# A change to a kernel

A Trainium2 kernel in raw Bass. Each change is traced through the code before it is run; then its result is given, and at the end why.

## The kernel

This version passes the check below. Parts that the changes do not touch are left out, as marked.

~~~python
from contextlib import ExitStack
import concourse.bass as bass
import numpy as np
from concourse import mybir
F32 = mybir.dt.float32
BF16 = mybir.dt.bfloat16
ALU = mybir.AluOpType
ACT = mybir.ActivationFunctionType
AX = mybir.AxisListType
B, S, D = 4, 512, 128
C, KC = 64, 77
HEADS = 16
HID = 512
NT = S // 128
SLOTS = 2
TURNS = B // SLOTS
# ... lines 17 to 22 stand in the diff
def const_table():
    i = np.arange(128)
    f = np.float32
    t = {}
    t["ident"] = np.eye(128, dtype=f)
# ... lines 28 to 44 left out
    t["rest"] = np.tile((S - 1.0 - np.arange(S, dtype=f))[None], (128, 1))
# ... lines 46 to 73 left out
class Steps:
    def __init__(self, sem, table):
        self.sem, self.table, self.n, self.known = sem, table, 0, bool(table)
    def did(self, *name):
        self.n += 1
        if name:
            self.table[name] = self.n
        return self.sem, 1
    def last(self):
        return self.sem, self.n
# ... lines 84 to 86 left out
def program(nc, xT, ctxT, const, packs, l2w, w1, w2, out, tables):
    ctx = ExitStack()
    with ctx:
        def sb(name, shape, dt=F32):
            return ctx.enter_context(nc.sbuf_tensor(name, shape, dt))
        def sem(name):
            return ctx.enter_context(nc.semaphore(name))
        ps = ctx.enter_context(nc.psum_tensor("ps", [128, 8, 512], F32))
        PSB = [ps[:, b, :] for b in range(8)]
        def lin(u):
            return PSB[u]
        def scb(i):
            return PSB[2 + i]
        def aux(u):
            return PSB[6 + u]
        ncst = sum(n for _, n in CONST)
        cst = sb("cst", [128, ncst])
        K, at = {}, 0
# ... lines 105 to 107 left out
        W = {}
# ... lines 109 to 124 left out
        xs = sb("xs", [128, SLOTS, S])
        xn = sb("xn", [128, SLOTS, S])
        sq = sb("sq", [128, SLOTS, S])
        rs = sb("rs", [128, SLOTS, S])
        x1 = sb("x1", [128, SLOTS, S])
        x2 = sb("x2", [128, SLOTS, S])
# ... lines 131 to 135 left out
        part = sb("part", [128, SLOTS, S])
        vx = sb("vx", [KC, SLOTS, 512])
        big = sb("big", [128, HEADS, S])
# ... lines 139 to 145 left out
        pick = sb("pick", [128, 128], BF16)
        bkm = sb("bkm", [128, 4])
        l2e = pt[:].rearrange("p a b -> p (a b)")[:, 0:2 * E2 * 512]
# ... lines 149 to 161 stand in the diff
        tiles_loaded = [sem(f"tiles_loaded{g}") for g in groups]
        gathered = [sem(f"gathered{n}") for n in range(B)]
        gated = sem("gated")
        l2_loaded = sem("l2_loaded")
        turn_ended = sem("turn_ended")
        turn_begins = sem("turn_begins")
        clearing = sem("clearing")
        turn_taken = sem("turn_taken")
        TENSOR = Steps(sem("tensor_steps"), tables[0])
        SCALAR = Steps(sem("scalar_steps"), tables[1])
        VECTOR = Steps(sem("vector_steps"), tables[2])
        POOL = Steps(sem("pool_steps"), tables[3])
        ALL = (TENSOR, SCALAR, VECTOR, POOL)
        block = ctx.enter_context(nc.Block())
        U = range(SLOTS)
# ... lines 177 to 214 left out
        def cplace(kind, u, a=0):
# ... lines 216 to 260 left out
        def cwT(u, e):
            return rs[0:e, u, :]
        def mixed(n):
            return big[:, 8 + 2 * (n % 2):10 + 2 * (n % 2), :].rearrange("p a (e f) -> p (a e) f", e=4)
        def chosen(n):
            return big[:, 12, 128 * (n % 4):128 * (n % 4) + 128]
# ... lines 267 to 273 stand in the diff
        where = table(13, 16).bitcast(mybir.dt.uint32)
# ... lines 275 to 290 stand in the diff
            return xall[:, 512 * b:512 * b + 512]
        def keyed(b):
            return qT[:, 1, b, :]
        def valued(b):
            return big[:, b, :]
        def prods(i, j):
            return big[:, 4 + j, :] if i % 2 == 0 else vt[:, j, :]
        def weighted(j):
# ... lines 299 to 304 stand in the diff
        def small4(a):
            return a.rearrange("p (c j h) -> p c j h", c=4, j=4)
# ... lines 307 to 310 left out
        QKV = [("k", 0), ("q", 0), ("k", 1), ("k", 2), ("k", 3), ("q", 1), ("q", 2), ("q", 3),
# ... lines 312 to 323 left out
        def _(sp):
            sp.dma_start(cst[:], const).then_inc(loaded["const"], 16)
            sp.dma_start(call[:], ctxT).then_inc(loaded["ctx"], 16)
            sp.dma_start(wt["l0"][:], packs["l0"]).then_inc(loaded["l0"], 16)
            sp.dma_start(xall[:], xT).then_inc(loaded["x"], 16)
            for g in ("l3", "l1", "l1f", "l2"):
                sp.dma_start(wt[g][:], packs[g]).then_inc(loaded[g], 16)
            end_turn(sp, None, 1)
            with sp.Fori(0, TURNS) as t:
                sp.wait_ge(*TENSOR["l1f", "AV", 31])
                sp.dma_start(l2e, l2w).then_inc(l2_loaded, 16)
# ... lines 335 to 343 stand in the diff
                sp.dma_start(big[:, 8 + k % 8, :], w1[:, bass.ds(e, 1), :].rearrange("p e f -> p (e f)"))                    .then_inc(w1_loaded[k % 8], 16)
            for k in range(8):
                first_matrix(k)
# ... lines 347 to 361 stand in the diff
            sp.wait_ge(stored, 16 * B)
        @block.gpsimd
        def _(pool):
            def turn(n):
                pool.wait_ge(turn_ended, 4 * n)
                pool.sem_inc(clearing, 1)
                for steps in ALL:
                    pool.sem_clear(steps.sem)
# ... lines 370 to 390 left out
            for i in range(B):
                pool.wait_ge(*VECTOR["l3f qkv", "q", i])
                pool.wait_ge(*VECTOR["l3f qkv", "k", 3])
                if i >= 2:
                    pool.wait_ge(*TENSOR["l3f S", i - 2])
                for j in (2, 3):
                    ins = pool.tensor_tensor(prods(i, j), qT[:, 0, i, :], keyed(j), ALU.mult)
                ins.then_inc(*POOL.did("l3f prod", i))
            pool.wait_ge(*TENSOR["l3f S", 3])
            for k in (3, 5, 15):
                ins = pool.memset(table(k), 0.0)
            ins.then_inc(*POOL.did("moe zeros"))
# ... lines 403 to 416 stand in the diff
            def norm(tag, src, ready, dim=128):
                for u in U:
                    pe.wait_ge(*ready(u))
                    pe.matmul(lin(u), K["centre"], src(u), start=True, stop=True).then_inc(*TENSOR.did(tag, "c", u))
                for u in U:
                    pe.wait_ge(*SCALAR[tag, "sq", u])
                    pe.matmul(aux(u), K["mean"], sq[:, u, :], start=True, stop=True).then_inc(*TENSOR.did(tag, "v", u))
            def cross(tag, dh):
# ... lines 425 to 450 left out
                def turned(u):
                    x = cplace("turned", u)
                    pe.wait_ge(*VECTOR[tag, "cut", u])
                    free(x)
                    for i in range(4):
                        mm = pe.transpose(PSB[cbank(x)].bitcast(BF16)[:, 128 * i:128 * i + 128],
                                          cut[:, i].rearrange("p c r -> p (c r)"), identb[:])
                    mm.then_inc(*TENSOR.did(tag, "turned", u))
# ... lines 459 to 526 left out
            def attend(tag, causal):
# ... lines 528 to 549 left out
                def turned(Q):
                    x = ring_turned(Q)
                    pe.wait_ge(*VECTOR[tag, "cut", Q])
                    free(x)
                    for i in range(4):
                        mm = pe.transpose(rbank(x).bitcast(BF16)[:, 128 * i:128 * i + 128],
                                          cut[:, i].rearrange("p c r -> p (c r)"), identb[:])
                    mm.then_inc(*TENSOR.did(tag, "turned", Q))
# ... lines 558 to 687 left out
            def cw_turn(tag, e):
                for u in U:
                    pe.wait_ge(*VECTOR[tag + " cw", u])
                    for i in range(4):
                        mm = pe.transpose(aux(u)[0:e, 128 * i:128 * i + 128], sm(u, 64 + 16 * i, e), ident)
                    mm.then_inc(*TENSOR.did(tag + " cwT", u))
            def experts(tag, E, W1, W2, src):
                def up(n):
                    e, u = n // 2, n % 2
                    for c in range(4):
                        if n:
                            pe.wait_ge(*SCALAR[tag + " act", (n - 1) // 2, (n - 1) % 2, c])
                        mm = pe.matmul(scb(c), W1(e)[:, 128 * c:128 * c + 128], src(u), start=True, stop=True)
                        mm.then_inc(*TENSOR.did(tag + " up", e, u, c))
                    if e:
                        pe.wait_ge(*SCALAR[tag + " rep", e - 1, u])
                    pe.matmul(aux(u), ident[0:E, e:e + 1].to_broadcast([E, 128]), cwT(u, E),
                              start=True, stop=True).then_inc(*TENSOR.did(tag + " rep", e, u))
                def down(n):
                    e, u = n // 2, n % 2
                    pe.wait_ge(*SCALAR[tag + " act", e, u, 3])
                    if e:
                        pe.wait_ge(*VECTOR[tag + " out", e - 1, u])
                    for c in range(4):
                        mm = pe.matmul(lin(u), W2(e)[:, 128 * c:128 * c + 128], hid[u][:, c, :], start=c == 0,
                                       stop=c == 3)
                    mm.then_inc(*TENSOR.did(tag + " down", e, u))
                for u in U:
                    pe.wait_ge(*VECTOR[tag + " cwT", u])
                up(0)
                for n in range(2 * E):
                    if n + 1 < 2 * E:
                        up(n + 1)
                    down(n)
# ... lines 722 to 735 left out
            with pe.Fori(0, TURNS) as t:
# ... lines 737 to 883 left out
                pe.wait_ge(loaded["l2"], 16)
# ... lines 885 to 887 left out
                for u in U:
# ... lines 889 to 893 left out
                    mm.then_inc(*TENSOR.did("l2x S", u))
                for u in U:
                    pe.wait_ge(*VECTOR["l2x nrm", u])
                    for i in range(4):
                        mm = pe.transpose(aux(u)[0:KC, 128 * i:128 * i + 128], pX(u)[:, 0, i, :], ident)
                    mm.then_inc(*TENSOR.did("l2x T", u))
                for u in U:
# ... lines 901 to 909 stand in the diff
                    mm.then_inc(*TENSOR.did("l2f r", u))
                for u in U:
                    pe.wait_ge(*SCALAR["l2f r", u])
                    for i in range(4):
                        for c in range(2):
# ... lines 915 to 924 stand in the diff
                norm("l3x", lambda u: xs[:, u, :], lambda u: VECTOR["l2f res", u])
                linear("l3x q", w["Wq"], lambda u: xn[:, u, :], lambda u: [VECTOR["l3x", "n", u]])
# ... lines 927 to 929 left out
            w = W["l3"]
            for b in range(B):
                pe.matmul(PSB[b], K["centre"], x_of(b), start=True, stop=True).then_inc(*TENSOR.did("l3f c", b))
            for b in range(B):
                pe.wait_ge(*SCALAR["l3f sq", b])
                pe.matmul(PSB[4 + b], K["mean"], squares(b), start=True, stop=True).then_inc(*TENSOR.did("l3f v", b))
            for n, (kind, b) in enumerate(QKV):
                if n < 4:
                    pe.wait_ge(*SCALAR["l3f rs", n])
# ... lines 939 to 944 left out
                pe.matmul(qkv_bank(n), w["Wqkv"][:, at:at + 128], zs(b), start=True, stop=True)\
                    .then_inc(*TENSOR.did("l3f qkv", kind, b))
# ... lines 947 to 1012 left out
            for n in range(B):
                for i in range(4):
                    mm = pe.transpose(PSB[n][:, 128 * i:128 * i + 128], y_of(n)[:, 128 * i:128 * i + 128], ident)
                mm.then_inc(*TENSOR.did("moe tokens", n))
            pe.transpose(PSB[5][0:E3, 0:128], w["b2"], ident).then_inc(*TENSOR.did("moe b2"))
# ... lines 1018 to 1022 left out
            pe.wait_ge(*VECTOR["moe experts"])
            experts_of = [pe.value_load(expert_of[0:1, k:k + 1], min_val=0, max_val=E3 - 1) for k in range(TILES)]
            def turn_group(g):
                pe.wait_ge(tiles_loaded[g], 16 * len(tiles_in(g)))
                if g >= 2:
                    pe.wait_ge(*VECTOR["moe turned", g - 2])
                else:
                    pe.wait_ge(*SCALAR["moe tokens", g])
                for k in tiles_in(g):
                    at = 128 * (k % 4)
                    mm = pe.transpose(PSB[g % 2][:, at:at + 128], loaded_tile(k), ident)
                mm.then_inc(*TENSOR.did("moe turned", g))
            def up(k):
# ... lines 1036 to 1042 stand in the diff
                pe.wait_ge(w1_loaded[k % 8], 16 * (k // 8 + 1))
                for c in range(4):
                    mm = pe.matmul(PSB[2 + k % 3][:, 128 * c:128 * c + 128], big[:, 8 + k % 8, 128 * c:128 * c + 128],
                                   turned_tile(k), start=True, stop=True)
# ... lines 1047 to 1071 stand in the diff
            def centred(n):
                pe.wait_ge(*VECTOR["z", n])
                pe.matmul(PSB[n], K["centre"], zs(n), start=True, stop=True).then_inc(*TENSOR.did("l3h c", n))
            def meaned(n):
                pe.wait_ge(*SCALAR["l3h sq", n])
                pe.matmul(PSB[4 + n], K["mean"], squares(n), start=True, stop=True).then_inc(*TENSOR.did("l3h v", n))
            for n in range(B + 1):
# ... lines 1079 to 1085 left out
        def _(act):
# ... lines 1087 to 1137 left out
            def attend(tag, causal):
# ... lines 1139 to 1148 left out
                for m in range(34):
# ... lines 1150 to 1165 left out
                    if m >= 5 and m % 4 == 1:
                        Q = (m - 5) // 4
# ... lines 1168 to 1181 left out
            def experts(tag, E, b1, func):
                for n in range(2 * E):
                    e, u = n // 2, n % 2
                    if n >= 2:
                        act.wait_ge(*TENSOR[tag + " down", e - 1, u])
                    for c in range(4):
                        act.wait_ge(*TENSOR[tag + " up", e, u, c])
                        A(hid[u][:, c, :], scb(c), func, bias=b1[:, 4 * e + c:4 * e + c + 1])\
                            .then_inc(*SCALAR.did(tag + " act", e, u, c))
                    act.wait_ge(*TENSOR[tag + " rep", e, u])
                    if e:
                        act.wait_ge(*VECTOR[tag + " out", e - 1, u])
                    A(sq[:, u, :], aux(u), ACT.Identity).then_inc(*SCALAR.did(tag + " rep", e, u))
# ... lines 1195 to 1212 left out
            with act.Fori(0, TURNS) as t:
# ... lines 1214 to 1264 left out
                for u in U:
                    act.wait_ge(*TENSOR["l2x T", u])
                    A(sq[0:KC, u, :], aux(u)[0:KC, :], ACT.Identity).then_inc(*SCALAR.did("l2x ev", u))
                act.wait_ge(loaded["l2"], 16)
                norm("l2f")
                gelu_set()
                for u in U:
                    act.wait_ge(*TENSOR["l2f r", u])
# ... lines 1273 to 1284 stand in the diff
                end_turn(act, SCALAR, t + 2)
            exp_set()
            for b in range(B):
                act.wait_ge(*TENSOR["l3f c", b])
                A(squares(b), PSB[b], ACT.Square).then_inc(*SCALAR.did("l3f sq", b))
            for b in range(B):
                act.wait_ge(*TENSOR["l3f v", b])
                A(rstds(b), PSB[4 + b], ACT.Ln, bias=eps).then_inc(*SCALAR.did())
                act.wait_ge(*SCALAR.last())
                A(rstds(b), rstds(b), ACT.Exp, scale=-0.5).then_inc(*SCALAR.did("l3f rs", b))
            for b in range(B):
                act.wait_ge(*TENSOR["l3f qkv", "v", b])
                A(valued(b), qkv_bank(8 + b), ACT.Identity, bias=W["l3"]["bqkv"][:, 2:3]).then_inc(*SCALAR.did("l3f value", b))
            def scores_out(i):
                act.wait_ge(*TENSOR["l3f S", i])
                if i:
                    act.wait_ge(*TENSOR["l3f T", i - 1])
                A(scores, PSB[0], ACT.Identity).then_inc(*SCALAR.did("l3f scores", i))
# ... lines 1303 to 1305 left out
            def shares_out(i):
# ... lines 1307 to 1309 left out
                A(shares_t, PSB[1], ACT.Identity).then_inc(*SCALAR.did("l3f shares", i))
            def norm2(i):
                act.wait_ge(*TENSOR["l3g c", i])
                A(squares(i), PSB[3], ACT.Square).then_inc(*SCALAR.did("l3g sq", i))
                act.wait_ge(*TENSOR["l3g v", i])
                A(rstds(i), PSB[2], ACT.Ln, bias=eps).then_inc(*SCALAR.did("l3g ln", i))
                act.wait_ge(*SCALAR.last())
                A(rstds(i), rstds(i), ACT.Exp, scale=-0.5).then_inc(*SCALAR.did("l3g rs", i))
# ... lines 1318 to 1326 left out
                if i < 2:
                    scores_out(i + 2)
# ... lines 1329 to 1336 stand in the diff
                if k >= 4:
                    act.wait_ge(*TENSOR["moe down", k - 4])
                for c in range(4):
                    ins = A(hidden(k)[:, 128 * c:128 * c + 128], PSB[2 + k % 3][:, 128 * c:128 * c + 128], ACT.Relu,
                            bias=table(7 + c, TILES)[:, k:k + 1])
                ins.then_inc(*SCALAR.did("moe hidden", k))
            for n in range(B):
                act.wait_ge(*TENSOR["l3h c", n])
                A(squares(n), PSB[n], ACT.Square).then_inc(*SCALAR.did("l3h sq", n))
                act.wait_ge(*TENSOR["l3h v", n])
                A(rstds(n), PSB[4 + n], ACT.Ln, bias=eps).then_inc(*SCALAR.did())
                act.wait_ge(*SCALAR.last())
                A(rstds(n), rstds(n), ACT.Exp, scale=-0.5).then_inc(*SCALAR.did("l3h rs", n))
        @block.vector
        def _(v):
            def chain(ins):
                ins.then_inc(*VECTOR.did())
                v.wait_ge(*VECTOR.last())
            def norm(tag, dst):
                for u in U:
                    v.wait_ge(*SCALAR[tag, "rs", u])
# ... lines 1358 to 1362 left out
            def residual(tag, u, y, g, bias=None):
                if bias is not None:
                    chain(v.tensor_scalar(xn[:, u, :], y, bias, None, ALU.add))
                    y = xn[:, u, :]
                v.scalar_tensor_tensor(xs[:, u, :], y, gate[:, g:g + 1], xs[:, u, :], ALU.mult, ALU.add)\
                    .then_inc(*VECTOR.did(tag, u))
            def context_kv(tag, bk, dh):
                for u in U:
                    v.wait_ge(*TENSOR[tag, "kv", u])
                    keys, vals = scb(2 * u), scb(2 * u + 1)
                    if dh == 32:
# ... lines 1374 to 1377 left out
                        last = v.tensor_copy(vx[:, u, :], vals[0:KC, :])
                    elif tag == "l2x":
                        v.tensor_scalar(kt[:, u, 0, :], keys[:, 0:KC], bk, None, ALU.add)
                        last = v.tensor_copy(vx[:, u, 0:128], vals[0:KC, 0:128])
                    else:
                        for k in range(4):
                            v.tensor_scalar(kt[:, u, k, :], keys[:, 0:KC], bk, K["part"][:, k:k + 1], ALU.add, ALU.mult)
                        last = v.tensor_tensor(vx[:, u, :].rearrange("p (k f) -> p k f", k=4),
# ... lines 1386 to 1434 left out
            def attend(tag, causal):
                def maxima(p):
                    i = p % 4
                    for c in range(4):
# ... lines 1439 to 1442 left out
                        if causal:
                            S = rbank(ring(p, c))[:, 0:128 * (i + 1)]
# ... lines 1445 to 1462 left out
                    v.tensor_tensor(xn[:, u, :], rs[:, u, :], K["rest"], ALU.mult).then_inc(*VECTOR.did())
# ... lines 1464 to 1504 left out
            def view(u, at, E):
                return sm(u, at, 64).rearrange("p (i e) -> p i e", i=4)[:, :, 0:E]
            def bc(a, E):
                return a.unsqueeze(2).to_broadcast([128, 4, E])
            def cw_turned(tag, e):
                for u in U:
                    v.wait_ge(*TENSOR[tag + " cwT", u])
                    v.tensor_copy(cwT(u, e), aux(u)[0:e, :]).then_inc(*VECTOR.did(tag + " cwT", u))
            def experts(tag, E, b2, acc):
                for n in range(2 * E):
                    e, u = n // 2, n % 2
                    v.wait_ge(*TENSOR[tag + " down", e, u])
                    v.wait_ge(*SCALAR[tag + " rep", e, u])
                    a = acc(u)
                    if e == 0:
                        v.scalar_tensor_tensor(a, lin(u), b2[:, 0:1], sq[:, u, :], ALU.add, ALU.mult)\
                            .then_inc(*VECTOR.did(tag + " out", e, u))
                    else:
                        t = part[:, u, :]
                        chain(v.scalar_tensor_tensor(t, lin(u), b2[:, e:e + 1], sq[:, u, :], ALU.add, ALU.mult))
                        v.tensor_tensor(a, a, t, ALU.add).then_inc(*VECTOR.did(tag + " out", e, u))
            def token_norm(tag, src):
                for u in U:
# ... lines 1528 to 1530 left out
                    for i in range(4):
                        last = v.bn_aggr(sm(u, 32 + 2 * i, 2), sm(u, 6 * i, 6))
                    last.then_inc(*VECTOR.did(tag, "st", u))
                for u in U:
                    v.wait_ge(*SCALAR[tag, "r", u])
                    for i in range(4):
                        last = v.tensor_scalar(xn[:, u, 128 * i:128 * i + 128], src(u)[:, 128 * i:128 * i + 128],
                                               sm(u, 32 + 2 * i, 1), sm(u, 44 + i, 1), ALU.subtract, ALU.mult)
                    last.then_inc(*VECTOR.did(tag, "n", u))
            def quantise(u, src, dst, mw, at):
# ... lines 1541 to 1547 left out
                for i in range(4):
                    last = v.tensor_scalar(src[:, i, :], src[:, i, :], inv[:, i:i + 1], 127.0, ALU.mult, ALU.min)
# ... lines 1550 to 1553 left out
            v.tensor_copy(identb[:], K["ident"])
# ... lines 1555 to 1575 left out
            with v.Fori(0, TURNS) as t:
# ... lines 1577 to 1617 left out
                for u in U:
                    for i in range(4):
                        if i == 0:
                            v.wait_ge(*TENSOR["l0f y", u, 3])
                        last = v.scalar_tensor_tensor(xn[:, u, 128 * i:128 * i + 128], lin(u)[:, 128 * i:128 * i + 128],
# ... lines 1623 to 1682 left out
                v.tensor_scalar(bkm[:], K["part"], w["bk"], None, ALU.mult).then_inc(*VECTOR.did())
# ... lines 1684 to 1688 left out
                for u in U:
# ... lines 1690 to 1692 left out
                    for k in range(4):
                        last = v.tensor_tensor(own[:, :, 128 * k:128 * k + 128],
# ... lines 1695 to 1751 left out
                v.wait_ge(loaded["l2"], 16)
                context_kv("l2x", w["bk"], 8)
                norm("l2x", lambda u: xn[:, u, :])
                for u in U:
                    v.wait_ge(*TENSOR["l2x q", u])
                    v.tensor_scalar(qT[:, u, 0, :], lin(u), w["bq"], None, ALU.add).then_inc(*VECTOR.did("l2x q", u))
                for u in U:
                    v.wait_ge(*TENSOR["l2x S", u])
# ... lines 1760 to 1764 left out
                    chain(v.tensor_reduce(s, pX(u)[:, 0], AX.X, ALU.add))
                    chain(v.reciprocal(s, s))
                    v.tensor_tensor(pX(u)[:, 0], pX(u)[:, 0], bc(s, KC), ALU.mult).then_inc(*VECTOR.did("l2x nrm", u))
# ... lines 1768 to 1773 stand in the diff
                    lgv, hv, h2, mx = view(u, 0, E2), view(u, 192, E2), view(u, 128, E2), sm(u, 256, 4)
                    chain(v.tensor_tensor(lgv, aux(u)[:, 0:64].rearrange("p (i e) -> p i e", i=4)[:, :, 0:E2],
                                          w["rb2r"].unsqueeze(1).to_broadcast([128, 4, E2]), ALU.add))
                    chain(v.tensor_reduce(mx, lgv, AX.X, ALU.max))
                    chain(v.tensor_tensor(lgv, lgv, bc(mx, E2), ALU.subtract))
                    chain(pick_first(hv, lgv, sm(u, 260, 4), E2))
                    chain(v.scalar_tensor_tensor(view(u, 64, E2), hv, -BIG, lgv, ALU.mult, ALU.add))
                    chain(pick_first(h2, view(u, 64, E2), sm(u, 260, 4), E2))
                    v.tensor_tensor(hv, hv, h2, ALU.add).then_inc(*VECTOR.did("l2f sub", u))
                for u in U:
                    v.wait_ge(*SCALAR["l2f e", u])
                    lgv, hv, s = view(u, 0, E2), view(u, 192, E2), sm(u, 256, 4)
                    chain(v.tensor_reduce(s, lgv, AX.X, ALU.add))
# ... lines 1787 to 1797 stand in the diff
                    v.wait_ge(*TENSOR["l3x q", u])
                    v.tensor_scalar(qT[:, u, 0, :], lin(u), 8 ** -0.5, None, ALU.mult)\
                        .then_inc(*VECTOR.did("l3x", "q", u))
                cross("l3x", 8)
                for u in U:
                    v.wait_ge(*TENSOR["l3x y", u])
                    residual("l3x res", u, lin(u), 3)
                    v.wait_ge(*VECTOR.last())
# ... lines 1806 to 1811 stand in the diff
                v.tensor_tensor(zs(b), PSB[b], rstds(b), ALU.mult).then_inc(*VECTOR.did("l3f n", b))
            def biased(n):
                kind, b = QKV[n]
                v.wait_ge(*TENSOR["l3f qkv", kind, b])
                at = "qkv".index(kind)
                v.tensor_scalar(qT[:, at, b, :], qkv_bank(n), w["bqkv"][:, at:at + 1], None, ALU.add)\
                    .then_inc(*VECTOR.did("l3f qkv", kind, b))
            def products(i):
                v.wait_ge(*VECTOR.last())
                if i >= 2:
                    v.wait_ge(*TENSOR["l3f S", i - 2])
# ... lines 1823 to 1852 left out
            def normed2(i):
                v.wait_ge(*SCALAR["l3g rs", i])
                v.tensor_tensor(y_of(i), PSB[3], rstds(i), ALU.mult).then_inc(*VECTOR.did("l3g n", i))
                v.wait_ge(*VECTOR.last())
                v.tensor_scalar(y_of(i), y_of(i), w["g1"], w["be1"], ALU.mult, ALU.add).then_inc(*VECTOR.did("l3g aff", i))
# ... lines 1858 to 1865 left out
            for i in range(B):
# ... lines 1867 to 1871 left out
                if i:
                    normed2(i - 1)
# ... lines 1874 to 1879 stand in the diff
            lg, hots, best = each(table(0)), each(table(1)), table(2, 16)
            top = best.unsqueeze(2).to_broadcast([128, 16, E3])
            v.wait_ge(*TENSOR["moe logits"])
# ... lines 1883 to 1885 left out
            chain(v.tensor_tensor(hots, hots, K["first"].unsqueeze(1).to_broadcast([128, 16, E3]), ALU.mult))
# ... lines 1887 to 1908 left out
            v.tensor_copy(where, table(2, 16)).then_inc(*VECTOR.did("moe where"))
# ... lines 1910 to 1914 left out
            v.tensor_copy(expert_of[:, 0:TILES], table(2, TILES)).then_inc(*VECTOR.did("moe experts"))
            v.tensor_scalar(table(12)[0:E3, 0:TILES], table(2, TILES)[0:E3, :], K["rowid"][0:E3, :], None, ALU.is_equal)
            v.wait_ge(*TENSOR["moe b2"])
            v.tensor_copy(table(11)[0:E3, :], PSB[5][0:E3, 0:128]).then_inc(*VECTOR.did("moe b2"))
            chain(v.tensor_scalar(table(4, TILES), table(2, TILES), -1.0, 8.0, ALU.mult, ALU.add))
            chain(v.tensor_tensor(past, table(4, TILES).unsqueeze(2).to_broadcast([128, TILES, E3]),
                                  K["first"].unsqueeze(1).to_broadcast([128, TILES, E3]), ALU.is_equal))
            picked = each(table(0, 256), TILES, 8)
            for c in range(4):
                chain(v.tensor_tensor(picked, past, w["b1"].rearrange("p (e c) -> p e c", c=4)[:, :, c].unsqueeze(1)
                                      .to_broadcast([128, TILES, E3]), ALU.mult))
# ... lines 1926 to 1940 stand in the diff
                v.scalar_tensor_tensor(x_of(n), y_of(n), table(2, 2)[:, 1:2], x_of(n), ALU.add, ALU.add)\
                    .then_inc(*VECTOR.did("out", n))
            for n in range(B):
# ... lines 1944 to 1952 left out
def declare(nc):
    def arg(name, shape):
        return nc.dram_tensor(name, shape, F32, kind="ExternalInput").ap()
    packs = {g: arg("in_" + g, (128, sum(c for _, _, c in items))) for g, items in GROUPS.items()}
    return (arg("in_x", (128, B * S)), arg("in_ctx", (C, B * KC)), arg("in_const", (128, sum(n for _, n in CONST))),
            packs, arg("in_l2w", (128, 2 * E2 * 512)), arg("in_w1", (128, E3, 512)), arg("in_w2", (128, E3, 512)),
            nc.dram_tensor("out_0", (128, B * S), F32, kind="ExternalOutput").ap())
# ... lines 1960 to 2021 left out
~~~

## The check

Each version is built for the chip and then run in the instruction-level simulator with its race detector on. The run must end, and the outputs must be finite and agree with the reference within bounds. A version can fail by a data race, a semaphore race, a deadlock, NaN or inf, wrong values, a read of memory that it has not written, or a refusal by the build. The simulator fills memory that was never written with NaN and refuses most reads of bytes that still belong to an earlier tile. The race detector takes semaphore waits and drains, with what follows from them, as order. Queue order serves between TensorE's matmuls and transposes, except in the row-tile case below; on another engine it does not order a compute instruction's write after an earlier compute instruction's read, whatever the distance. It also counts as data races, when nothing orders them, two engines on one PSUM bank and 32-partition quadrant, reads included; two matmuls from different row tiles of one tiling mode into one bank and quadrant; and two Pool instructions in which different Q7 cores both read or both write the same 16 partitions, the cores being counted from each operand's start partition. A wait on an engine's compute instruction covers its earlier compute instructions. Most reads of SBUF or PSUM bytes last written under another tensor's name are refused, padding included.

## Change 1, to the kernel above

~~~diff
--- before.py
+++ after.py
@@ -17,6 +17,7 @@
 E1, CAP = 8, int(1.2 * B * S / 8)
 E2, E3 = 4, 8
 TILES = B * S // 128 + E3 - 1
+ROW = 132
 EPS = 1e-5
 MAGIC = 1.5 * 2.0 ** 23
 BIG = 3.0e38
@@ -149,13 +150,14 @@
         hid = [big[:, 4 * u:4 * u + 4, :] for u in range(SLOTS)]
         flat = pt[:].rearrange("p a b -> p (a b)")
         groups = range((TILES + 3) // 4)
-        by_expert = nc.dram_tensor("by_expert", (TILES * 128, D), F32, kind="Internal").ap()
-        answers = nc.dram_tensor("answers", (TILES * 128, D), F32, kind="Internal").ap()
+        by_expert = nc.dram_tensor("by_expert", (TILES * 128, ROW), F32, kind="Internal").ap()
+        answers = nc.dram_tensor("answers", (B * S + TILES * 128, D), F32, kind="Internal").ap()
         def sm(u, at, n):
             return small[:, u, at:at + n]
         loaded = {g: sem("loaded_" + g) for g in ["const", "x", "ctx", "w2", *GROUPS]}
         stored = sem("stored")
         filled = sem("filled")
+        fill_ready = sem("fill_ready")
         scattered = sem("scattered")
         answered = sem("answered")
         w1_loaded = [sem(f"w1_loaded{j}") for j in range(8)]
@@ -267,7 +269,7 @@
         def y_of(n):
             return flat[:, 512 * n:512 * n + 512]
         def tokens(i):
-            return flat[:, 2048 + 128 * i:2048 + 128 * i + 128]
+            return flat[:, 2048 + ROW * i:2048 + ROW * i + ROW] if i < 15 else xs[:, 0, 0:ROW]
         routing = vt[:].rearrange("p j f -> p (j f)")
         def table(k, n=128):
             return routing[:, 128 * k:128 * k + n]
@@ -275,16 +277,19 @@
         expert_of = table(14, 32).bitcast(mybir.dt.int32)
         def tiles_in(g):
             return range(4 * g, min(4 * g + 4, TILES))
+        rows_of_tiles = big[:, 0:6, :].rearrange("p a s -> p (a s)")
         def loaded_tile(k):
-            return big[:, k // 4, 128 * (k % 4):128 * (k % 4) + 128]
+            return rows_of_tiles[:, ROW * k:ROW * k + 128]
+        def token_of(k):
+            return rows_of_tiles[:, ROW * k + 128:ROW * k + 129].bitcast(mybir.dt.uint32)
         def turned_tile(k):
             return qT[:, k // 16, k // 4 % 4, 128 * (k % 4):128 * (k % 4) + 128]
         def turned_group(g):
             return qT[:, g // 4, g % 4, 0:128 * len(tiles_in(g))]
         def hidden(k):
             return (x1 if k % 4 < 2 else x2)[:, k % 2, :]
-        def answer_group(g):
-            return (part, sq, rs)[g // 2][:, g % 2, 0:128 * len(tiles_in(g))]
+        def answer(k):
+            return (part, sq, rs)[k // 8][:, k // 4 % 2, 128 * (k % 4):128 * (k % 4) + 128]
         def returned(i):
             return big[:, i // 4, 128 * (i % 4):128 * (i % 4) + 128]
         def x_of(b):
@@ -299,6 +304,7 @@
             return flat[:, 2048 + 512 * j:2560 + 512 * j]
         kt_flat = kt[:].rearrange("p u g k -> p (u g k)")
         spread, expd, most, total = kt_flat[:, 0:128], kt_flat[:, 128:192], kt_flat[:, 192:208], kt_flat[:, 208:224]
+        numbers, spare_rows, spare_ids = kt_flat[:, 224:240], kt_flat[:, 240:240 + TILES], kt_flat[:, 264:264 + 4 * TILES]
         scores, shares, shares_t = xs[:, 0, :], xs[:, 1, :], spare[:, 0:512]
         def by_slot(a):
             return a.rearrange("p (c j h r) -> p c j h r", c=4, j=4, h=4)[:, :, :, :, 0]
@@ -335,9 +341,12 @@
                 sp.wait_ge(l2_loaded, 16)
                 end_turn(sp, None, t + 2)
             sp.dma_start(pp[:].rearrange("p a b s -> p (a b) s"), w2).then_inc(loaded["w2"], 16)
-            sp.dma_start(by_expert.rearrange("(t p) d -> p t d", p=128),
+            sp.dma_start(by_expert[:, 0:D].rearrange("(t p) d -> p t d", p=128),
                          K["ident"].unsqueeze(1).to_broadcast([128, TILES, 128])).then_inc(filled, 16)
-            sp.wait_ge(filled, 16)
+            sp.wait_ge(fill_ready, 3)
+            sp.dma_start(by_expert[:, D:ROW].rearrange("(t p) d -> p t d", p=128),
+                         spare_ids.rearrange("p (t d) -> p t d", d=ROW - D)).then_inc(filled, 16)
+            sp.wait_ge(filled, 32)
             sp.wait_ge(*VECTOR["moe experts"])
             def first_matrix(k):
                 e = sp.value_load(expert_of[0:1, k:k + 1], min_val=0, max_val=E3 - 1)
@@ -347,15 +356,16 @@
             sp.wait_ge(scattered, 16 * 16)
             for g in groups:
                 for k in tiles_in(g):
-                    sp.dma_start(loaded_tile(k), by_expert[128 * k:128 * k + 128, :]).then_inc(tiles_loaded[g], 16)
+                    sp.dma_start(rows_of_tiles[:, ROW * k:ROW * k + ROW], by_expert[128 * k:128 * k + 128, :])\
+                        .then_inc(tiles_loaded[g], 16)
             for k in range(8, TILES):
                 sp.wait_ge(*TENSOR["moe up", k - 8])
                 first_matrix(k)
-            for g in groups:
-                sp.wait_ge(*VECTOR["moe answer", g])
-                n = len(tiles_in(g))
-                sp.dma_start(answers[512 * g:512 * g + 128 * n, :].rearrange("(t p) d -> p t d", p=128),
-                             answer_group(g).rearrange("p (t d) -> p t d", t=n)).then_inc(answered, 16)
+            sp.wait_ge(answered, 16 * TILES)
+            for n in range(B):
+                sp.dma_start(big[:, n, :].rearrange("p (t d) -> p t d", t=4),
+                             answers[512 * n:512 * n + 512, :].rearrange("(t p) d -> p t d", p=128))\
+                    .then_inc(gathered[n], 16)
             for n in range(B):
                 sp.wait_ge(*VECTOR["out", n])
                 sp.dma_start(out[:, 512 * n:512 * n + 512], x_of(n)).then_inc(stored, 16)
@@ -403,14 +413,13 @@
             pool.wait_ge(filled, 16)
             for i in range(16):
                 pool.wait_ge(*VECTOR["moe where"])
-                pool.wait_ge(*SCALAR["moe tokens", i // 4])
+                pool.wait_ge(*SCALAR["moe tokens", i // 4] if i < 15 else SCALAR["moe token tile"])
                 pool.indirect_dma_start(by_expert, bass.IndirectOffsetOnAxis(ap=where[:, i:i + 1], axis=0), tokens(i),
                                         None).then_inc(scattered, 16)
-            pool.wait_ge(answered, 16 * len(groups))
-            for i in range(16):
-                pool.indirect_dma_start(returned(i), None, answers,
-                                        bass.IndirectOffsetOnAxis(ap=where[:, i:i + 1], axis=0))\
-                    .then_inc(gathered[i // 4], 16)
+            for k in range(TILES):
+                pool.wait_ge(*VECTOR["moe answer", k])
+                pool.indirect_dma_start(answers, bass.IndirectOffsetOnAxis(ap=token_of(k), axis=0), answer(k), None)\
+                    .then_inc(answered, 16)
         @block.tensor
         def _(pe):
             ident = K["ident"]
@@ -901,9 +910,12 @@
                     pe.wait_ge(*SCALAR["l2x ev", u])
                     pe.matmul(lin(u), vx[:, u, 0:128], sq[0:KC, u, :], start=True, stop=True)\
                         .then_inc(*TENSOR.did("l2x y", u))
+                pe.transpose(scb(3)[0:E2, 0:128], w["be2"], ident).then_inc(*TENSOR.did("l2f b2"))
                 norm("l2f", lambda u: xs[:, u, :], lambda u: VECTOR["l2x res", u])
                 for u in U:
                     pe.wait_ge(*VECTOR["l2f", "n", u])
+                    if u:
+                        pe.wait_ge(*VECTOR["l2f b2"])
                     for c in range(2):
                         mm = pe.matmul(scb(2 * u + c), w["rW1"][:, 128 * c:128 * c + 128], xn[:, u, :], start=True,
                                        stop=True)
@@ -915,10 +927,41 @@
                             mm = pe.matmul(aux(u)[:, 16 * i:16 * i + E2], hid[u][:, c, 128 * i:128 * i + 128],
                                            w["rW2"][:, E2 * c:E2 * c + E2], start=c == 0, stop=c == 1)
                     mm.then_inc(*TENSOR.did("l2f logits", u))
-                cw_turn("l2f", E2)
                 pe.wait_ge(l2_loaded, 16)
-                experts("l2f", E2, lambda e: l2e[:, 512 * e:512 * e + 512],
-                        lambda e: l2e[:, 512 * (E2 + e):512 * (E2 + e) + 512], lambda u: xn[:, u, :])
+                def up(n):
+                    e, u = n // 2, n % 2
+                    for c in range(4):
+                        if n:
+                            pe.wait_ge(*SCALAR["l2f act", n - 1, c])
+                        pe.matmul(scb(c), l2e[:, 512 * e + 128 * c:512 * e + 128 * c + 128], xn[:, u, :], start=True,
+                                  stop=True).then_inc(*TENSOR.did("l2f up", n, c))
+                def down(n):
+                    e, u = n // 2, n % 2
+                    pe.wait_ge(*SCALAR["l2f act", n, 3])
+                    if e:
+                        pe.wait_ge(*VECTOR["l2f out", n - 2])
+                    W2 = l2e[:, 512 * (E2 + e):512 * (E2 + e) + 512]
+                    for i in range(4):
+                        for c in range(4):
+                            mm = pe.matmul(lin(u)[:, 128 * i:128 * i + 128], hid[u][:, c, 128 * i:128 * i + 128],
+                                           W2[:, 128 * c:128 * c + 128], start=c == 0, stop=c == 3)
+                    mm.then_inc(*TENSOR.did("l2f down", n))
+                up(0)
+                for n in range(2 * E2):
+                    if n + 1 < 2 * E2:
+                        up(n + 1)
+                    down(n)
+                    if n == 2:
+                        cw_turn("l2f", E2)
+                for u in U:
+                    pe.wait_ge(*VECTOR["l2f cwT", u])
+                    pe.wait_ge(*VECTOR["l2f out", 2 * E2 - 2 + u])
+                    for i in range(4):
+                        pe.matmul(aux(u)[:, 128 * i:128 * i + 128], x2[:, u, 128 * i:128 * i + 128], ident, start=True,
+                                  stop=False)
+                        mm = pe.matmul(aux(u)[:, 128 * i:128 * i + 128], part[0:E2, 0, 0:128],
+                                       cwT(u, E2)[:, 128 * i:128 * i + 128], start=False, stop=True)
+                    mm.then_inc(*TENSOR.did("l2f sum", u))
                 w = W["l3"]
                 pe.wait_ge(loaded["l3"], 16)
                 context_kv("l3x", w["Wk"], w["Wv"], cs, 8)
@@ -1036,7 +1079,7 @@
                 if k % 4 == 0:
                     pe.wait_ge(*VECTOR["moe turned", k // 4])
                 if k < 3:
-                    pe.wait_ge(*SCALAR["moe tokens", 3])
+                    pe.wait_ge(*SCALAR["moe token tile"])
                     pe.wait_ge(*VECTOR["moe b2"])
                 else:
                     pe.wait_ge(*SCALAR["moe hidden", k - 3])
@@ -1047,25 +1090,25 @@
                 mm.then_inc(*TENSOR.did("moe up", k))
             def down(k):
                 pe.wait_ge(*SCALAR["moe hidden", k])
-                if k >= 8 and k % 4 == 0:
-                    pe.wait_ge(*VECTOR["moe answer", k // 4 - 2])
-                at = 128 * (k % 4)
-                o = PSB[5 + k // 4 % 2][:, at:at + 128]
+                if k >= 3:
+                    pe.wait_ge(*VECTOR["moe answer", k - 3])
+                o = PSB[5 + k % 3][:, 0:128]
                 for c in range(4):
                     W2 = pp[:].rearrange("p a b f -> p (a b) f")[:, :, 128 * c:128 * c + 128][:, bass.ds(experts_of[k], 1), :]
                     pe.matmul(o, hidden(k)[:, 128 * c:128 * c + 128], W2.rearrange("p e f -> p (e f)"), start=c == 0,
                               stop=False)
                 pe.matmul(o, table(12)[0:E3, k:k + 1].to_broadcast([E3, 128]), table(11)[0:E3, :], start=False, stop=True)\
                     .then_inc(*TENSOR.did("moe down", k))
+            turn_group(0)
             for k in range(TILES + 2):
-                if k % 4 == 0 and k // 4 in groups:
-                    turn_group(k // 4)
                 if k < TILES:
                     up(k)
+                if k % 4 == 1 and k // 4 + 1 in groups:
+                    turn_group(k // 4 + 1)
                 if k >= 2:
                     down(k - 2)
             def home(n):
-                pe.wait_ge(gathered[n], 64)
+                pe.wait_ge(gathered[n], 16)
                 for i in range(4 * n, 4 * n + 4):
                     mm = pe.transpose(PSB[n][:, 128 * (i % 4):128 * (i % 4) + 128], returned(i), ident)
                 mm.then_inc(*TENSOR.did("moe home", n))
@@ -1273,12 +1316,22 @@
                     for c in range(2):
                         ins = A(hid[u][:, c, :], scb(2 * u + c), ACT.Gelu, bias=W["l2"]["rb1"][:, c:c + 1])
                     ins.then_inc(*SCALAR.did("l2f r", u))
+                def hidden_values(n):
+                    e, u = n // 2, n % 2
+                    act.wait_ge(*TENSOR["l2f down", n - 2] if e else TENSOR["l2f logits", u])
+                    for c in range(4):
+                        act.wait_ge(*TENSOR["l2f up", n, c])
+                        A(hid[u][:, c, :], scb(c), ACT.Gelu, bias=W["l2"]["be1"][:, 4 * e + c:4 * e + c + 1])\
+                            .then_inc(*SCALAR.did("l2f act", n, c))
+                hidden_values(0)
+                hidden_values(1)
                 exp_set()
                 for u in U:
                     act.wait_ge(*VECTOR["l2f sub", u])
                     A(lg(u, E2), lg(u, E2), ACT.Exp).then_inc(*SCALAR.did("l2f e", u))
                 gelu_set()
-                experts("l2f", E2, W["l2"]["be1"], ACT.Gelu)
+                for n in range(2, 2 * E2):
+                    hidden_values(n)
                 exp_set()
                 norm("l3x")
                 cross("l3x", 8)
@@ -1329,8 +1382,11 @@
             norm2(3)
             for n in range(B):
                 act.wait_ge(*TENSOR["moe tokens", n])
-                A(flat[:, 2048 + 512 * n:2048 + 512 * n + 512], PSB[n], ACT.Identity)\
+                whole = 4 if n < 3 else 3
+                A(flat[:, 2048 + ROW * 4 * n:2048 + ROW * (4 * n + whole)].rearrange("p (t r) -> p t r", r=ROW)[:, :, 0:128],
+                  PSB[n][:, 0:128 * whole].rearrange("p (t r) -> p t r", r=128), ACT.Identity)\
                     .then_inc(*SCALAR.did("moe tokens", n))
+            A(tokens(15)[:, 0:128], PSB[3][:, 384:512], ACT.Identity).then_inc(*SCALAR.did("moe token tile"))
             act.wait_ge(*VECTOR["moe b1"])
             for k in range(TILES):
                 act.wait_ge(*TENSOR["moe up", k])
@@ -1768,6 +1824,8 @@
                 for u in U:
                     v.wait_ge(*TENSOR["l2x y", u])
                     residual("l2x res", u, lin(u), 2, w["bv"])
+                v.wait_ge(*TENSOR["l2f b2"])
+                v.tensor_copy(part[0:E2, 0, 0:128], scb(3)[0:E2, 0:128]).then_inc(*VECTOR.did("l2f b2"))
                 norm("l2f", lambda u: xn[:, u, :])
                 for u in U:
                     v.wait_ge(*TENSOR["l2f logits", u])
@@ -1787,11 +1845,24 @@
                     chain(v.reciprocal(s, s))
                     chain(v.tensor_tensor(lgv, lgv, bc(s, E2), ALU.mult))
                     v.tensor_tensor(view(u, 64, E2), lgv, hv, ALU.mult).then_inc(*VECTOR.did("l2f cw", u))
-                cw_turned("l2f", E2)
-                experts("l2f", E2, w["be2"], lambda u: x2[:, u, :])
-                for u in U:
-                    v.wait_ge(*VECTOR["l2f out", E2 - 1, u])
-                    residual("l2f res", u, x2[:, u, :], 6)
+                v.wait_ge(*VECTOR.last())
+                def weighed(n):
+                    e, u = n // 2, n % 2
+                    v.wait_ge(*TENSOR["l2f down", n])
+                    if e:
+                        v.wait_ge(*VECTOR["l2f out", n - 2])
+                    for i in range(4):
+                        o, a, by = lin(u)[:, 128 * i:128 * i + 128], x2[:, u, 128 * i:128 * i + 128], view(u, 64, E2)[:, i, e:e + 1]
+                        last = (v.scalar_tensor_tensor(a, o, by, a, ALU.mult, ALU.add) if e else
+                                v.tensor_scalar(a, o, by, None, ALU.mult))
+                    last.then_inc(*VECTOR.did("l2f out", n))
+                for n in range(2 * E2):
+                    weighed(n)
+                    if n == 2:
+                        cw_turned("l2f", E2)
+                for u in U:
+                    v.wait_ge(*TENSOR["l2f sum", u])
+                    residual("l2f res", u, aux(u), 6)
                 context_kv("l3x", 0.0, 8)
                 norm("l3x", lambda u: xn[:, u, :])
                 for u in U:
@@ -1806,6 +1877,15 @@
                     v.tensor_copy(xall[:, bass.ds((t * SLOTS + u) * S, S)], xs[:, u, :])
                 end_turn(v, VECTOR, t + 2)
             w = W["l3"]
+            v.tensor_scalar(spare_rows, K["rest"][:, 0:TILES], -128.0, 128.0 * 511 + B * S, ALU.mult, ALU.add)
+            v.tensor_scalar(numbers, K["rest"][:, 0:16], -128.0, 128.0 * 511, ALU.mult, ALU.add)\
+                .then_inc(fill_ready, 1)
+            v.wait_ge(fill_ready, 1)
+            v.tensor_scalar(numbers, numbers, K["rowid"], None, ALU.add)
+            v.tensor_scalar(spare_rows, spare_rows, K["rowid"], None, ALU.add).then_inc(fill_ready, 1)
+            v.wait_ge(fill_ready, 2)
+            v.tensor_copy(spare_ids.bitcast(mybir.dt.uint32).rearrange("p (t d) -> p t d", d=ROW - D),
+                          spare_rows.unsqueeze(2).to_broadcast([128, TILES, ROW - D])).then_inc(fill_ready, 1)
             v.tensor_copy(spread.rearrange("p (h f) -> p h f", h=4), K["part"].unsqueeze(2).to_broadcast([128, 4, 32]))
             for b in range(B):
                 v.wait_ge(*SCALAR["l3f rs", b])
@@ -1874,6 +1954,9 @@
                 if i < 3:
                     normalised(i + 1)
                 attended(i)
+            v.tensor_copy(flat[:, 2048:2048 + 15 * ROW].rearrange("p (t r) -> p t r", r=ROW)[:, :, 128].bitcast(mybir.dt.uint32),
+                          numbers[:, 0:15])
+            v.tensor_copy(tokens(15)[:, 128:129].bitcast(mybir.dt.uint32), numbers[:, 15:16]).then_inc(*VECTOR.did("moe number"))
             normed2(3)
             def each(a, n=16, m=8):
                 return a[:, 0:n * m].rearrange("p (n m) -> p n m", m=m)
@@ -1926,15 +2009,16 @@
                 chain(v.tensor_reduce(table(7 + c, TILES), picked, AX.X, ALU.add))
             v.tensor_scalar(table(2, 1), w["g2"], gate[:, 7:8], None, ALU.mult)
             v.tensor_scalar(table(2, 2)[:, 1:2], w["be2"], gate[:, 7:8], None, ALU.mult).then_inc(*VECTOR.did("moe b1"))
-            for g in groups:
+            def turned(g):
                 v.wait_ge(*TENSOR["moe turned", g])
                 v.tensor_copy(turned_group(g), PSB[g % 2][:, 0:128 * len(tiles_in(g))]).then_inc(*VECTOR.did("moe turned", g))
-                if g >= 1:
-                    v.wait_ge(*TENSOR["moe down", 4 * g - 1])
-                    v.tensor_copy(answer_group(g - 1), PSB[5 + (g - 1) % 2]).then_inc(*VECTOR.did("moe answer", g - 1))
-            g = groups[-1]
-            v.wait_ge(*TENSOR["moe down", TILES - 1])
-            v.tensor_copy(answer_group(g), PSB[5 + g % 2][:, 0:128 * len(tiles_in(g))]).then_inc(*VECTOR.did("moe answer", g))
+            turned(0)
+            for k in range(TILES + 2):
+                if k % 4 == 1 and k // 4 + 1 in groups:
+                    turned(k // 4 + 1)
+                if k >= 2:
+                    v.wait_ge(*TENSOR["moe down", k - 2])
+                    v.tensor_copy(answer(k - 2), PSB[5 + (k - 2) % 3][:, 0:128]).then_inc(*VECTOR.did("moe answer", k - 2))
             def result(n):
                 v.wait_ge(*SCALAR["l3h rs", n])
                 chain(v.scalar_tensor_tensor(y_of(n), PSB[n], table(2, 1), rstds(n), ALU.mult, ALU.mult))
~~~

### Trace

1. Hunks in order.
 - Constants: `ROW = 132`.
 - DRAM and semaphores: `by_expert` gets 132 columns, `answers` gets 2048 + 2944 rows, and `fill_ready` is new.
 - Views: `tokens(i)` is 132 wide (tile 15 in `xs`), with `rows_of_tiles`, `token_of`, `answer(k)`, and `numbers`, `spare_rows`, `spare_ids` in `kt_flat`.
 - SP: two fills on `filled`, 132-wide tile loads, and the final gather.
 - Pool: scatters into `by_expert`, then scatters answers.
 - PE: `l2f b2`, token-major expert `down`, `l2f sum`, and the moe loop on banks 5, 6, 7.
 - ScalarE: `hidden_values` and the token copies.
 - VectorE: `weighed`, the ids, the `moe number` writes and the reordered moe loop.

2. Sizes. TILES = 2048/128 + 7 = 23. `rows_of_tiles` needs 23·132 = 3036 of 3072 columns. `spare_rows` ends at 263, `spare_ids` is 264 to 355, and `kt` holds about 2·4·77 = 616. `tokens(14)` ends at 2048 + 1980 = 4028, and `l2e` covers `flat` to 4096. All fit.

3. Are columns 129 to 131 of each token row unwritten? `pt` was filled by the `l2e` DMA under that same name, and `xs` has been written as `scores`. The scatter reads leftover finite data there, and only column 128 is used later.

4. `l2f b2`: the transpose writes bank 5, partitions 0 to 3. The earlier reader is VectorE's `context_kv`. PE has waited on `VECTOR["l2x nrm", u]`, which covers it. The `rW1` matmul for u=1 reuses bank 5 after `VECTOR["l2f b2"]`.

5. Expert pipeline.
 - `up(0)` follows both `SCALAR["l2f r", u]` waits; `up(1)` waits on act 0; `down(0)` waits on `("l2f act", 0, 3)`.
 - `hidden_values(0)` waits on logits 0, so `hid[0]` is free. `hidden_values(2)` waits on down 0.
 - `down(2)` waits on out 0, which needs `cw`, the Exp, and therefore only hidden values 0 and 1. No cycle.
 - `cw_turn` comes on PE after `down(2)`, and VectorE serves it after `weighed(2)`.
 - Last trip: `down(7)` waits on out 5, and the sum waits on outs 6 and 7.

6. Is `down` correct as written? `hid` chunks [hid, tokens] are stationary and W2 chunks [hid, d] moving, so the result is [tokens, d], and `view(u, 64, E2)[:, i, e:e+1]` is per token. The sum transposes through `ident` and adds be2ᵀ·cw. The groups in a bank run one after another, so a later `start=True` hits only finished sums, the Trainium skill's condition on `has_written`. `part[0:4]` is no longer a temporary in this section.

7. `l2f res` reads `aux(u)` after `l2f sum`. The next writer is the l3x `mean` matmul, which follows the centre matmuls that wait on `VECTOR["l2f res", u]`. Ordered.

8. Ids. `rest` is 511 − i, so `numbers` is 128i plus `rowid` and `spare_rows` is 2048 + 128t plus `rowid`. `v.wait_ge(fill_ready, 1)` and `(fill_ready, 2)` separate the dependent VectorE operations, and SP waits for 3 before it reads `spare_ids`.

9. The fill. SP issues
 `sp.dma_start(by_expert[:, 0:D]...).then_inc(filled, 16)`, then, after `fill_ready`, `sp.dma_start(by_expert[:, D:ROW]...).then_inc(filled, 16)`. No wait on the first lies between them. SP itself waits for 32. What does Pool wait for? The context line is still `pool.wait_ge(filled, 16)`.
 With two DMAs adding 16 each, 16 can come from the first, from the second, or from parts of both: a DMA's 16 is one step per engine, and the Trainium skill warns that two in-flight DMAs on one semaphore can satisfy a wait before the first has landed. So this wait proves neither fill complete.

10. Does another wait close that? Before each scatter Pool waits on `VECTOR["moe where"]` and a ScalarE token step. VectorE itself increments `fill_ready`; the printed lines show no wait by VectorE, ScalarE or PE on `filled`. SP's 32 wait precedes only its own later loads and stores, and the printed path to `moe where` takes nothing from them. The second fill's completion is therefore unordered with Pool.

11. Consequence: each scatter writes 132-column rows, columns 128 to 131 included, that the second fill also writes. If the fill lands late, token numbers are replaced by spare ids. That is a DRAM write-write race as well, but it follows the ambiguous wait at 16, which executes first on Pool.

12. Token writes. VectorE's column 128 writes and ScalarE's 0:128 copies are disjoint. `moe number` precedes `moe where` on VectorE, so Pool sees it. `tokens(15)` waits on `SCALAR["moe token tile"]`.

13. Moe loop. k=0: `up(0)` after `turned` 0. k=1: `up(1)`, `turn_group(1)`. k=5: `up(5)`, `turn_group(2)` after turned 0, then `down(3)` after answer 0. VectorE at k=5 does turned 2, then answer 3. Last, k=24: `down(22)` waits on answer 19. Banks 5 to 7 rotate with a wait each, and `up` uses 2 to 4. No cycle.

14. Return. Pool's `token_of(k)` is covered through `moe answer`, down, turned and `tiles_loaded`. SP waits for `answered` 16·23, the full total, before overwriting `big[:, 0..3]`. `gathered[n]` now gets one DMA, and PE waits for 16. All 2048 token rows of `answers` are written if the numbers are intact.

15. Weighing. The l2f rewrite, the ids and the return path close by their waits. What remains is `pool.wait_ge(filled, 16)` against two unordered increments of 16. It is present on every schedule and is met before the scatter whose overlapping write is the second symptom. The forecast is a semaphore race, with a data race on `by_expert` as the next candidate.

Verdict before the run: it fails with a semaphore race (chance of passing: 8 in 100).

### Result

The version failed with a semaphore race.

~~~text
SemaphoreRace: Pool (I-641) waits for semaphore $110 filled >= 16, which can be met by SP (I-79) (incremented it to 16) and also by SP (I-81) (incremented it to 32): on hardware the wait may pass after either.
~~~

## Trying a fix

Step 9 found this: Pool (I-641) waits for $110 `filled` >= 16, while SP's I-79 and I-81, the two fills, together bring it to 32. Pool must wait for 32, the complete total, which also orders the scatter after the ids' fill.

~~~diff
--- before.py
+++ after.py
@@ -411,5 +411,5 @@
                 ins = pool.memset(table(k), 0.0)
             ins.then_inc(*POOL.did("moe zeros"))
-            pool.wait_ge(filled, 16)
+            pool.wait_ge(filled, 32)
             for i in range(16):
                 pool.wait_ge(*VECTOR["moe where"])
~~~

Only the two fills add to `filled`, 16 each, so 32 requires both and no schedule leaves either write open beside the scatters. SP issues the second after `fill_ready` reaches 3, which VectorE supplies without waiting for Pool's scatters, so no cycle arises. The other totals match: `scattered` 256, `answered` 16 times 23. The remaining risk is a hidden data race, likely at the `moe number` writes into `flat` and `xs`, whose earlier readers are partly in left-out lines. Chance of passing: 77 in 100.

The patched version passed the check.

The run confirms that a wait for 32 on `filled` removes the reported race and that no other fault stops the check; the patched version was not run on a chip. The patch cures the fault. It gives up only the overlap of Pool's scatters with a fill still in flight, which was never safe. The forecast's doubt about the `moe number` writes, which rested partly on left-out lines, was not borne out.

## Why change 1 failed

The message names the wait and the two increments that can each meet it. Of two DMA increments of 16 each, the one that a wait for 16 does not count is safe only when it is ordered after the wait, or after the increment that the wait counted. The second fill's increment was ordered after neither: SP did not wait for the first fill before it issued the second, and `fill_ready` does not depend on Pool's wait. The Trainium skill's page on DMA gives the hardware reason: up to 16 engines finish independently, so 16 can be a mix of both DMAs. In the kernel before the change one DMA incremented `filled`, and 16 was its full count.

The result on a chip could be wrong: the printed lines give Pool no other order after either fill, so a late fill could overwrite token data or token numbers with fill values. This harm was not run.

The trace in hindsight. The forecast of the trace was right, and step 9 decided it. Step 10 searched the printed waits for another order and found none; part of the path to `moe where` is left out, so that search rests on printed lines only.

The overlapping write of step 11 was not reported. The patched version does not have it, since 32 covers both fills. Recounted: 23 tiles, 3036 of 3072 columns, `tokens(14)` ending at 4028, and `spare_ids` at 264 to 355 all hold. Step 2's "about 2·4·77 = 616" rests on a shape of `kt` that is not printed.

To carry over. When a change adds a second DMA on an existing semaphore, check every wait on that semaphore, on all engines. If the second DMA's increments are ordered neither after such a wait nor after the first DMA's full count, a wait for 16 proves neither DMA landed. If they are ordered after either, the wait for 16 still proves the first DMA landed, but never the second.
